# A change to a kernel

A Trainium2 kernel in raw Bass. Each change is traced through the code before it is run; then its result is given, and at the end why.

## The inputs

From the reference program:

~~~python
kernel_name = 'mk_seq_postln_d1_jaxref_r4_7abe9d'
_drawn_inputs = setup_inputs
def setup_inputs(seed: int=0):
    np.random.seed(seed)
    _w = jnp.asarray
    def _L0_attn_setup():
        import math
        import jax, jax.numpy as jnp
        import numpy as np
        B, T, D_MODEL, N_HEADS = (2, 512, 256, 16)
        HEAD_DIM = D_MODEL // N_HEADS
        def _alibi_slopes(n_heads: int) -> np.ndarray:
            def pow2(n):
                start = 2.0 ** (-(8.0 / n))
                return [start * start ** i for i in range(n)]
            if math.log2(n_heads).is_integer():
                s = pow2(n_heads)
            else:
                cp = 2 ** math.floor(math.log2(n_heads))
                base = pow2(cp)
                extra = pow2(2 * cp)[1::2]
                s = base + extra[:n_heads - cp]
            return np.asarray(s, dtype=np.float32)
        SLOPES = jnp.asarray(_alibi_slopes(N_HEADS))
        key = jax.random.key(seed)
        k1, k2, k3 = jax.random.split(key, 3)
        x = jax.random.normal(k1, (B, T, D_MODEL), dtype=jnp.float32)
        Wqkv = jax.random.normal(k2, (D_MODEL, 3 * D_MODEL), dtype=jnp.float32) * 0.02
        Wout = jax.random.normal(k3, (D_MODEL, D_MODEL), dtype=jnp.float32) * 0.02
        return {'x': x, 'Wqkv': Wqkv, 'Wout': Wout}
    _L0_attn_in = _L0_attn_setup()
    def _L0_ffn_setup():
        import jax, jax.numpy as jnp
        import numpy as np
        DIM = 256
        HIDDEN = 768
        SCALE = 1.0 / 127.0
        def _dequant(w_int, dtype):
            return w_int.astype(dtype) * jnp.asarray(SCALE, dtype)
        key = jax.random.key(seed)
        k_x, k_g, k_u, k_d = jax.random.split(key, 4)
        x = jax.random.normal(k_x, (4, 512, DIM), dtype=jnp.float32)
        w_gate = jax.random.randint(k_g, (HIDDEN, DIM), -127, 128, dtype=jnp.int32)
        w_up = jax.random.randint(k_u, (HIDDEN, DIM), -127, 128, dtype=jnp.int32)
        w_down = jax.random.randint(k_d, (DIM, HIDDEN), -127, 128, dtype=jnp.int32)
        return {'x': x, 'w_gate': w_gate, 'w_up': w_up, 'w_down': w_down}
    _L0_ffn_in = _L0_ffn_setup()
    _d = {'L0_attn_x': _L0_attn_in['x'], 'L0_attn_Wqkv': _L0_attn_in['Wqkv'], 'L0_attn_Wout': _L0_attn_in['Wout'], 'L0_ffn_w_gate': _L0_ffn_in['w_gate'], 'L0_ffn_w_up': _L0_ffn_in['w_up'], 'L0_ffn_w_down': _L0_ffn_in['w_down']}
    _x0 = _d['L0_attn_x']
    _d['L0_attn_x'] = jax.random.normal(jax.random.fold_in(jax.random.key(seed), 1), (32, 512, 256), dtype=_x0.dtype)
    del _x0
    return _d
def setup_inputs(seed=0):
    import zlib
    import numpy as np
    out = dict(_drawn_inputs(seed))
    spreads = {}
    factors = {}
    for name, (base, spread) in spreads.items():
        noise = np.random.default_rng([zlib.crc32(name.encode()), seed]).standard_normal(out[name].shape)
        drawn = base * np.exp(spread * noise) if base else spread * noise
        out[name] = jnp.asarray(drawn.astype(out[name].dtype))
    for name, factor in factors.items():
        out[name] = (out[name] * factor).astype(out[name].dtype)
    return out
~~~

## The kernel

This version passes the check below. Parts that the changes do not touch are left out, as marked.

~~~python
from contextlib import ExitStack
import numpy as np
import concourse.bass as bass
from concourse import mybir
F32 = mybir.dt.float32
F32R = mybir.dt.float32r
BF16 = mybir.dt.bfloat16
I32 = mybir.dt.int32
ALU = mybir.AluOpType
ACT = mybir.ActivationFunctionType
AX = mybir.AxisListType
P = 128
HALF = P // 2
HEADS, HEAD_DIM = 16, 16
UNIT_HEADS = P // HEAD_DIM
UNIT_PAIRS = UNIT_HEADS // 2
GROUP = 4
BANK, BANKS = 512, 8
TILES = 5
SPLIT_ROWS = 3 * HEAD_DIM
ALIBI_ROWS, COARSE_ROWS, MAX_ROWS = 4, 10, 2
PASS1_ROWS = SPLIT_ROWS + ALIBI_ROWS
MAX_ROW = HALF - MAX_ROWS
MASKED = -1.5e38
COARSELY_MASKED = -2.0 ** 100
EPS = 1e-5
W_SCALE = float(np.float32(1.0 / 127.0))
QB2_PARTS, QB0, QB1, QB3, QB2 = 0, 3, 4, 5, 6
MAX_PLANES = 7
PV_PARTS = ((0, 1), (1, 4))
S, F, V = "scores", "first", "pv"
NORM_BEHIND = 4
ATTENTION = ((S, 0), (F, 0), (S, 1), (F, 1), (S, 2), (F, 2), (V, -2, 1, 0), (S, 3), (F, 3), (F, 4), (S, 4), (V, -2, 1, 1),
             (F, 5), (S, 5), (F, 6), (S, 6), (F, 7), (V, -1, 0, 0), (V, -1, 0, 1), (S, 7), (F, 8), (S, 8), (F, 9), (S, 9))
H_BUFFERS = 4
def alibi_slopes():
    start = 2.0 ** (-(8.0 / HEADS))
    return np.asarray([start * start ** i for i in range(HEADS)], dtype=np.float32)
def constants(tokens, scale):
# ... lines 40 to 43 left out
    ones = np.ones(tokens, np.float32)
    rows = np.zeros((ALIBI_ROWS + COARSE_ROWS + MAX_ROWS, 2, HEADS, tokens), np.float32)
    stretch = np.arange(tokens) // -(-tokens // COARSE_ROWS)
    for h in range(HEADS):
        rows[0, 0, h], rows[0, 1, h] = slope_hi[h] * ones, position
        rows[1, 0, h], rows[1, 1, h] = slope_lo[h] * ones, position
        rows[2, 0, h], rows[2, 1, h] = position, -slope_hi[h] * ones
        rows[3, 0, h], rows[3, 1, h] = position, -slope_lo[h] * ones
        for s in range(COARSE_ROWS):
            rows[4 + s, 0, h] = stretch == s
            rows[4 + s, 1, h] = np.where(stretch > s, np.float32(COARSELY_MASKED), np.float32(0))
        rows[14, 1, h] = rows[15, 1, h] = -ones
    identity = np.eye(P, dtype=np.float32)
    stair = np.where(np.arange(HALF)[None, :] > np.arange(HALF)[:, None], np.float32(MASKED), np.float32(0)).astype(np.float32)
    stair[HALF - 1] = MASKED
    turned = np.zeros((2, HALF, P), np.float32)
    turned[0, :, :HALF] = turned[1, :, :HALF] = turned[1, :, HALF:] = np.eye(HALF)
    turned[:, HALF - 1, :] = 0
    turned[1, HALF - 1, :HALF] = 1
    planes = [turned[0], turned[1], np.concatenate([stair, stair], 1)]
    return rows, np.stack([identity] + [np.concatenate([table, table]) for table in planes], 1)
class Plan:
    def __init__(self, batches):
        self.batches, self.units = batches, 2 * batches
        self.order, self.norms_due = [], []
        self.banks, self.before = {}, {}
        self.user, self.used = [None] * BANKS, list(range(-BANKS, 0))
        for w in range(-2, self.units + 5):
            self.attention(w)
            self.rest(w)
    def add(self, *step):
        self.order.append(step)
    def occupy(self, step, banks):
        self.banks[step] = banks
        self.before[step] = list(dict.fromkeys(self.user[i] for i in banks if self.user[i] is not None))
        for i in banks:
            self.user[i], self.used[i] = step, len(self.order)
        self.add(*step)
    def resume(self, step, earlier):
        self.banks[step] = self.banks[earlier]
        for i in self.banks[step]:
            self.user[i], self.used[i] = step, len(self.order)
        self.add(*step)
    def norms(self):
        for step in self.norms_due:
            self.add(*step)
        self.norms_due = []
    def take(self, *step):
        self.occupy(step, [min(range(BANKS), key=lambda i: self.used[i])])
    def by_age(self, pairs):
        return sorted(pairs, key=lambda i: max(self.used[2 * i:2 * i + 2]))
    def has(self, u):
        return 0 <= u < self.units
    def attention(self, w):
        pairs = self.by_age(range(BANKS // 2))
        score_pairs, first_pairs = [pairs[0], pairs[2]], [pairs[1], pairs[3]]
        held = None
        for what, k, *rest in ATTENTION:
            if what == F and self.has(w):
                pair = first_pairs[k % 2]
                self.occupy(("first", w, k), [2 * pair, 2 * pair + 1])
                self.add("row_max", w, k)
            elif what == S and self.has(w - 1):
                pair = next(p for p in self.by_age(score_pairs) if p != held)
                self.occupy(("scores", w - 1, k), [2 * pair, 2 * pair + 1])
                self.add("exp", w - 1, k)
                self.add("select", w - 1, k)
                if k == NORM_BEHIND:
                    self.norms()
            elif what == V and self.has(w + k):
                u, (g, part) = w + k, rest
                if part == 0:
                    held = self.by_age(score_pairs)[0]
                    self.occupy(("pv", u, g, 0), [2 * held])
                else:
                    self.resume(("pv", u, g, 1), ("pv", u, g, 0))
                    self.add("pv_copy", u, g)
                    self.add("send", u, g)
                    if g == 1:
                        self.add("fetch", u)
                    held = None
        self.norms()
        if self.has(w):
            self.add("combine", w)
    def split(self, *step):
        self.take(*step)
        self.add("split_hi", *step)
        self.add("split_lo", *step)
    def transposed(self, what, n):
        for c in range(2):
            self.split(what, n, c)
    def project(self, u, side):
        if self.has(u):
            self.split("project", u, side)
            if side == 1:
                self.add("spread", u)
    def values(self, b, t0):
        self.take("values", b, t0)
        self.add("values_out", b, t0)
    def max_row(self, u):
        if self.has(u):
            self.split("max_row", u)
            self.add("store_max", u)
    def project_out(self, b, t0):
        self.take("out", b, t0)
        self.add("residual1", b, t0)
    def gate_up(self, b, part, tiles):
        for m in tiles:
            self.take("gate_up", b, part, m)
            self.add("tanh", b, part, m)
            self.add("silu", b, part, m)
            if m > 0:
                self.add("split_h", b, part, m - 1)
    def down(self, b, part):
        self.add("split_h", b, part, 5)
        self.take("down", b, part)
        self.add("residual2", b, part)
        self.add("norm2", b, part)
    def rest(self, w):
        k, part = w // 2, 1 - w % 2
        ffn = k - 2 - part
        has_ffn = 0 <= ffn < self.batches
        has_out = part == 1 and 0 <= k - 2 < self.batches
        if self.has(w + 1):
            self.add("gather", w + 1)
        if self.has(w - 3):
            self.add("divide", w - 3)
        if part == 0:
            if has_ffn:
                self.transposed("x1", ffn)
            self.project(w + 2, 0)
            if w == -1:
                self.ffn_weights()
            self.max_row(w)
        if has_ffn:
            self.gate_up(ffn, part, range(0, 2))
        if self.has(w - 3):
            self.add("attn_hi", w - 3)
            self.add("attn_lo", w - 3)
        if part == 1:
            self.max_row(w)
        if self.has(w - 2):
            self.add("recip", w - 2)
            self.add("send_recip", w - 2)
        if part == 0 and 0 <= k - 1 < self.batches:
            self.add("load_residual", k - 1)
        if has_ffn:
            self.gate_up(ffn, part, range(2, 3))
        if part == 1 and 0 <= k + 1 < self.batches:
            self.transposed("x", k + 1)
            if k + 2 < self.batches:
                self.add("load_x", k + 2)
        if has_ffn:
            self.gate_up(ffn, part, range(3, 4))
        if has_out:
            self.project_out(k - 2, 0)
            self.project_out(k - 2, 2)
        if has_ffn:
            self.gate_up(ffn, part, range(4, 6))
        if has_out:
            self.add("norm1", k - 2, 0)
            self.norms_due.append(("norm1", k - 2, 2))
        if part == 1:
            self.project(w + 2, 0)
        if has_ffn:
            self.down(ffn, part)
        self.project(w + 2, 1)
        if part == 0 and 0 <= k + 1 < self.batches:
            self.values(k + 1, 0)
            self.values(k + 1, 2)
        if self.has(w - 2):
            self.add("fetch_recip", w - 2)
    def ffn_weights(self):
        self.add("as_float")
        for which, tiles, parts in ((0, 2, 6), (1, 2, 6), (2, 6, 2)):
            for c in range(tiles):
                for r0 in range(0, parts, 4):
                    self.take("weight", which, c, r0)
                    self.add("weight_out", which, c, r0)
def tally(order, *kinds):
    return {step: i + 1 for i, step in enumerate(s for s in order if s[0] in kinds)}
class Once:
    def __init__(self, engine):
        self.engine, self.reached = engine, {}
    def wait_ge(self, sem, value):
        if value > self.reached.get(sem.name, 0):
            self.reached[sem.name] = value
            self.engine.wait_ge(sem, value)
def build(nc, x, w_qkv, w_out, w_gate, w_up, w_down, edge_rows, squares, out):
    batches, tokens, dim = x.shape
    hidden = w_gate.shape[0]
    blocks = tokens // P
    kd = dim // P
    kh = hidden // P
    scale = HEAD_DIM ** -0.5
    units = batches * 2
    half_tokens = tokens // 2
    assert tokens == BANK and HEADS == 2 * UNIT_HEADS and kd == 2 and blocks == 4 and kh == 6
    plan = Plan(batches)
    order = plan.order
    n_work = tally(order, "x", "x1", "project", "values", "max_row", "out", "gate_up", "down", "weight")
    n_first, n_row_max, n_combine = tally(order, "first"), tally(order, "row_max"), tally(order, "combine")
    n_scores, n_exp, n_select, n_pv = tally(order, "scores"), tally(order, "exp"), tally(order, "select"), tally(order, "pv")
    n_hi, n_lo = tally(order, "split_hi"), tally(order, "split_lo")
    n_values, n_pv_copy = tally(order, "values_out"), tally(order, "pv_copy")
    n_recip, n_divide, n_attn_hi, n_attn_lo = tally(order, "recip"), tally(order, "divide"), tally(order, "attn_hi"), tally(order, "attn_lo")
    n_tanh, n_silu, n_split_h = tally(order, "tanh"), tally(order, "silu"), tally(order, "split_h")
    n_weight = tally(order, "weight_out")
    n_residual1, n_residual2 = tally(order, "residual1"), tally(order, "residual2")
    n_norm1, n_norm2 = tally(order, "norm1"), tally(order, "norm2")
    weights_turned = len(n_weight)
    with ExitStack() as ctx:
        def sb(name, shape, dt=F32):
            return ctx.enter_context(nc.sbuf_tensor(name, shape, dt))
        def ps(name, shape, dt=F32):
            return ctx.enter_context(nc.psum_tensor(name, shape, dt))
        def sem(name):
            return ctx.enter_context(nc.semaphore(name))
# ... lines 262 to 268 left out
        q_rows = [sb(f"q_rows{i}", [P, UNIT_PAIRS, tokens], F32R) for i in range(2)]
# ... lines 270 to 276 left out
        max_hi, max_lo = sb("max_hi", [UNIT_HEADS, tokens], F32R), sb("max_lo", [UNIT_HEADS, tokens], F32R)
# ... lines 278 to 284 left out
        x1t_hi, x1t_lo = sb("x1t_hi", [P, kd, tokens], F32R), sb("x1t_lo", [P, kd, tokens], F32R)
        stats1, moments1 = sb("stats1", [P, blocks, 6]), sb("moments1", [P, blocks, 2])
        stats2, moments2 = sb("stats2", [P, 2, 6]), [sb(f"moments2_{i}", [P, 2, 2]) for i in range(2)]
        var1, mean1, rstd1 = sb("var1", [P, blocks]), sb("mean1", [P, blocks]), sb("rstd1", [P, blocks])
# ... lines 289 to 292 left out
        bounce = nc.dram_tensor("bounce", [2, 4, HEAD_DIM, UNIT_PAIRS, 2, tokens], F32, kind="Internal").ap()
        pv_bounce = nc.dram_tensor("pv_bounce", [2, 2, GROUP, 2, HEAD_DIM, tokens], F32, kind="Internal").ap()
        recip_bounce = nc.dram_tensor("recip_bounce", [2, UNIT_HEADS, tokens], F32, kind="Internal").ap()
        edge_copy = nc.dram_tensor("edge_copy", list(edge_rows.shape), F32, kind="Internal").ap()
        pairs = [ps(f"pair{i}", [P, 2, BANK]) for i in range(BANKS // 2)]
        def bank_of(step):
            i = plan.banks[step][0]
            return pairs[i // 2][:, i % 2, :]
        def pair_of(step):
            return pairs[plan.banks[step][0] // 2]
# ... lines 303 to 305 left out
        s_bounced = [sem(f"s_bounced{i}") for i in range(2)]
        s_max_stored = [sem(f"s_max_stored{i}") for i in range(2)]
        s_sent = [[sem(f"s_sent{i}{g}") for g in range(2)] for i in range(2)]
        s_fetched = [sem(f"s_fetched{i}") for i in range(2)]
        s_recip_sent = [sem(f"s_recip_sent{i}") for i in range(2)]
        s_recip_fetched = [sem(f"s_recip_fetched{i}") for i in range(2)]
        s_result_out = [sem(f"s_result_out{i}") for i in range(2)]
        s_work, s_first, s_scores, s_pv = sem("s_work"), sem("s_first"), sem("s_scores"), sem("s_pv")
        s_hi, s_values, s_exp, s_pv_copy, s_tanh, s_weight = (sem(n) for n in ("s_hi", "s_values", "s_exp", "s_pv_copy", "s_tanh", "s_weight"))
        s_lo, s_row_max, s_combine, s_recip, s_divide = (sem(n) for n in ("s_lo", "s_row_max", "s_combine", "s_recip", "s_divide"))
        s_attn_hi, s_attn_lo = sem("s_attn_hi"), sem("s_attn_lo")
        s_silu_half, s_silu, s_ready, s_split_w, s_float = (sem(n) for n in ("s_silu_half", "s_silu", "s_ready", "s_split_w", "s_float"))
        s_residual1, s_stats1, s_moments1 = sem("s_residual1"), sem("s_stats1"), sem("s_moments1")
        s_residual2, s_stats2, s_moments2 = sem("s_residual2"), sem("s_stats2"), sem("s_moments2")
        s_select, s_h_hi, s_split_h = sem("s_select"), sem("s_h_hi"), sem("s_split_h")
        s_var1, s_rstd1, s_norm1, s_var2, s_rstd2, s_norm2 = (sem(n) for n in ("s_var1", "s_rstd1", "s_norm1", "s_var2", "s_rstd2", "s_norm2"))
        edge_fills, gathers, stores = 8, 8, 4
        CONSTS_READY, SPLIT_W_READY, SPLIT_W_DONE, AS_FLOAT = 6, 2, 4, 3
        def flat(buffer, first, size):
            dims = " ".join("abc"[:len(buffer.shape) - 1])
            return buffer[:].rearrange(f"p {dims} -> p ({dims})")[:, first:first + size]
        raw_qkv = flat(probs[0], 0, kd * 3 * dim).rearrange("p (k n) -> p k n", k=kd)
        raw_out = flat(probs[0], kd * 3 * dim, kd * dim).rearrange("p (k n) -> p k n", k=kd)
        gate_f = flat(probs[1], 0, kh * dim).rearrange("p (t n) -> p t n", t=kh)
        up_f = flat(probs[1], kh * dim, kh * dim).rearrange("p (t n) -> p t n", t=kh)
        down_f = flat(probs[1], 2 * kh * dim, kd * hidden).rearrange("p (t n) -> p t n", t=kd)
        squares_sb = flat(x1[0], 0, 4 * P).rearrange("p (s n) -> p s n", n=P)
        split_tiles = {
            "x": lambda n, c: (P, xt_hi[:, c, :], xt_lo[:, c, :]),
            "x1": lambda n, c: (P, x1t_hi[:, c, :], x1t_lo[:, c, :]),
            "project": lambda u, side: (P, staged_hi[:, side, :], staged_lo[:, side, :]),
            "max_row": lambda u: (UNIT_HEADS, max_hi[:, :], max_lo[:, :]),
        }
        def bank_emptied(step):
            if step[0] == "values":
                return s_values, n_values[("values_out",) + step[1:]]
            if step[0] == "out":
                return s_residual1, n_residual1[("residual1",) + step[1:]]
            if step[0] == "gate_up":
                return s_silu, n_silu[("silu",) + step[1:]]
            if step[0] == "down":
                return s_residual2, n_residual2[("residual2",) + step[1:]]
            if step[0] == "weight":
# ... lines 349 to 353 left out
            if step[0] == "scores":
                return s_exp, n_exp[("exp",) + step[1:]]
            return s_lo, n_lo[("split_lo",) + step]
        block = ctx.enter_context(nc.Block())
        @block.sync
        def _(sync):
            e = Once(sync)
            sync.dma_start(x_sb[:, :, :], x[0].rearrange("(t p) d -> p t d", p=P)).then_inc(s_x, 16)
            sync.dma_start(squares_sb, squares).then_inc(s_const, 16)
            sync.dma_start(raw_qkv, w_qkv.rearrange("(k p) n -> p k n", p=P)).then_inc(s_weights[0], 16)
            sync.dma_start(edge_copy, edge_rows).then_inc(s_edge_copied, 16)
            sync.dma_start(raw_out, w_out.rearrange("(k p) n -> p k n", p=P)).then_inc(s_weights[0], 16)
            sync.dma_start(gate_f.bitcast(I32), w_gate.rearrange("(t p) n -> p t n", p=P)).then_inc(s_weights[1], 16)
            sync.dma_start(up_f.bitcast(I32), w_up.rearrange("(t p) n -> p t n", p=P)).then_inc(s_weights[1], 16)
            sync.dma_start(down_f.bitcast(I32), w_down.rearrange("(t p) n -> p t n", p=P)).then_inc(s_weights[1], 16)
            e.wait_ge(s_edge_copied, 16)
            for z in range(2):
                for rows, side in ((q_rows[z], 0), (k_rows[z], 1)):
                    for s in range(2):
                        sync.dma_start(rows[s * HALF + SPLIT_ROWS:(s + 1) * HALF, :, :].bitcast(F32),
                                       edge_copy[:, side, z * UNIT_HEADS + s:(z + 1) * UNIT_HEADS:2, :]).then_inc(s_edge, 16)
            for step in order:
                kind, key = step[0], step[1:]
                if kind == "load_x":
                    n, = key
                    e.wait_ge(s_work, n_work["x", n - 1, 1])
                    sync.dma_start(x_sb[:, :, :], x[n].rearrange("(t p) d -> p t d", p=P)).then_inc(s_x, 16)
                elif kind == "load_residual":
                    m, = key
                    if m >= 2:
                        e.wait_ge(s_residual2, n_residual2["residual2", m - 2, 1])
                    else:
                        e.wait_ge(s_ready, CONSTS_READY)
                    sync.dma_start(x1[m % 2][:, :, :], x[m].rearrange("(t p) d -> p t d", p=P)).then_inc(s_x1_in[m % 2], 16)
                elif kind == "spread":
                    u, = key
                    z = u % 2
                    e.wait_ge(s_hi, n_hi["split_hi", "project", u, 1])
                    e.wait_ge(s_lo, n_lo["split_lo", "project", u, 1])
                    if u >= 2:
                        e.wait_ge(s_gathered[z], (u // 2) * 16 * gathers)
                    for n, (source, side) in enumerate(((staged_hi, 0), (staged_lo, 0), (staged_hi, 1), (staged_lo, 1))):
                        sync.dma_start(bounce[z, n].rearrange("d p s t -> (p s) d t"), source[:, side, :].bitcast(F32)).then_inc(s_bounced[z], 16)
                elif kind == "gather":
                    u, = key
                    z = u % 2
                    e.wait_ge(s_edge, 16 * edge_fills)
                    e.wait_ge(s_bounced[z], (u // 2 + 1) * 16 * 4)
                    if u >= 2:
                        e.wait_ge(s_scores, n_scores["scores", u - 2, 2 * TILES - 1])
                    for s in range(2):
                        for rows, r0, n0, n in ((q_rows[z], 0, 0, 2), (k_rows[z], 0, 2, 1), (k_rows[z], 1, 2, 2), (q_rows[z], 2, 0, 1)):
                            r = s * HALF + r0 * HEAD_DIM
                            sync.dma_start(rows[r:r + n * HEAD_DIM, :, :].bitcast(F32),
                                           bounce[z, n0:n0 + n, :, :, s, :].rearrange("n d p t -> (n d) p t")).then_inc(s_gathered[z], 16)
                elif kind == "store_max":
                    u, = key
                    e.wait_ge(s_hi, n_hi["split_hi", "max_row", u])
                    e.wait_ge(s_lo, n_lo["split_lo", "max_row", u])
                    for r, source in enumerate((max_hi, max_lo)):
                        for s in range(2):
                            row = s * HALF + MAX_ROW + r
                            sync.dma_start(q_rows[u % 2][row:row + 1, :, :].bitcast(F32),
                                           source[s * UNIT_PAIRS:(s + 1) * UNIT_PAIRS, :].bitcast(F32)).then_inc(s_max_stored[u % 2], 16)
                elif kind == "send":
                    u, g = key
                    z = u % 2
                    e.wait_ge(s_pv_copy, n_pv_copy["pv_copy", u, g])
                    if u >= 2:
                        e.wait_ge(s_fetched[z], (u // 2) * 16 * 2)
                    sync.dma_start(pv_bounce[z, g].rearrange("h c d t -> (h c d) t"), pv_t[g][:, :]).then_inc(s_sent[z][g], 16)
                elif kind == "fetch":
                    u, = key
                    z = u % 2
                    for g in range(2):
                        e.wait_ge(s_sent[z][g], (u // 2 + 1) * 16)
                    if u >= 2:
                        e.wait_ge(s_attn_lo, n_attn_lo["attn_lo", u - 2])
                        e.wait_ge(s_recip, n_recip["recip", u - 2])
                    parts = pv_bounce[z].rearrange("g h c d t -> (g h) c d t")
                    sync.dma_start(sums[z][:, :], parts[:, 1, 0, :].rearrange("h (a n) -> h a n", n=sums[z].shape[1])).then_inc(s_fetched[z], 16)
                    sync.dma_start(attn[z][:, :], parts[:, 0, :, :]).then_inc(s_fetched[z], 16)
                elif kind == "send_recip":
                    u, = key
                    z = u % 2
                    e.wait_ge(s_recip, n_recip["recip", u])
                    if u >= 2:
                        e.wait_ge(s_recip_fetched[z], (u // 2) * 16)
                    sync.dma_start(recip_bounce[z].rearrange("h (a n) -> h a n", n=sums[z].shape[1]), small_recips[z][:, :]).then_inc(s_recip_sent[z], 16)
                elif kind == "fetch_recip":
                    u, = key
                    z = u % 2
                    e.wait_ge(s_recip_sent[z], (u // 2 + 1) * 16)
                    if u >= 2:
                        e.wait_ge(s_divide, n_divide["divide", u - 2])
                    r = recip_bounce[z]
                    wide = bass.AP(tensor=r.tensor, offset=r.offset, ap=[list(r.ap[0]), [0, HEAD_DIM], list(r.ap[1])])
                    sync.dma_start(recips[z][:, :], wide).then_inc(s_recip_fetched[z], 16)
                elif kind == "norm2":
                    b, part = key
                    e.wait_ge(s_norm2, 2 * n_norm2[step])
                    sync.dma_start(out[b, part * 2 * P:(part + 1) * 2 * P, :].rearrange("(t p) d -> p t d", p=P),
                                   result[part][:, :, :]).then_inc(s_result_out[part], 16)
            for part in range(2):
                sync.wait_ge(s_result_out[part], 16 * batches)
        @block.tensor
        def _(tensor):
            e = Once(tensor)
            def mm(o, lhs, rhs, start, stop, **kw):
                return tensor.matmul(o, lhs, rhs, start=start, stop=stop, skip_group_check=True, **kw)
            def turn(o, i):
                return tensor.transpose(o, i, ident[0:i.shape[0], 0:i.shape[0]])
            def both(o, lhs, rhs, start, stop):
                for s in range(2):
                    made = mm(o(s), lhs(s * HALF), rhs(s * HALF), start, stop, tile_position=(s * HALF, 0))
                return made
            for step in order:
# ... lines 471 to 473 left out
                if kind in ("x", "x1"):
                    n, c = key
                    bank = bank_of(step)
                    if kind == "x":
                        e.wait_ge(s_ready, CONSTS_READY)
                        e.wait_ge(s_x, 16 * (n + 1))
                        source = x_sb
                    else:
                        e.wait_ge(s_norm1, blocks * (n + 1))
                        source = x1[n % 2]
                    for t in range(blocks):
                        made = turn(bank[:, t * P:(t + 1) * P], source[:, t, c * P:(c + 1) * P])
                    made.then_inc(s_work, 1)
                elif kind == "project":
                    u, side = key
                    bank = bank_of(step)
                    col = side * dim + (u % 2) * P
                    e.wait_ge(s_lo, n_lo["split_lo", "x", u // 2, 1])
                    e.wait_ge(s_split_w, SPLIT_W_DONE)
                    terms = [(w, xx, c) for w, xx in ((wqkv_hi, xt_hi), (wqkv_hi, xt_lo), (wqkv_lo, xt_hi)) for c in range(kd)]
# ... lines 494 to 496 left out
                elif kind == "values":
                    b, t0 = key
                    bank = bank_of(step)
                    e.wait_ge(s_lo, n_lo["split_lo", "x", b, 1])
                    e.wait_ge(s_split_w, SPLIT_W_DONE)
                    terms = [(w, xx, c) for w, xx in ((wqkv_hi, xt_hi), (wqkv_lo, xt_hi), (wqkv_hi, xt_lo)) for c in range(kd)]
# ... lines 503 to 507 left out
                elif kind == "first":
# ... lines 509 to 511 left out
                    g, tile = i // TILES, i % TILES
                    e.wait_ge(s_gathered[u % 2], (u // 2 + 1) * 16 * gathers)
                    def rows(buffer, p, c0, n):
                        return lambda r: buffer[r:r + PASS1_ROWS, p, c0:c0 + n]
                    halves = pair[:, :, :].rearrange("p s (b c n) -> p s b c n", b=blocks, c=2)
# ... lines 517 to 543 left out
                elif kind == "scores":
# ... lines 545 to 547 left out
                    g, tile = i // TILES, i % TILES
                    e.wait_ge(s_max_stored[u % 2], (u // 2 + 1) * 16 * stores)
                    def block_rows(p, j, c0):
                        return both(lambda s: pair[:, s, c0:c0 + tokens - j * P], lambda r: k[r:r + HALF, p, j * P:(j + 1) * P],
                                    lambda r: q[r:r + HALF, p, j * P:tokens], True, True)
# ... lines 553 to 589 left out
                elif kind == "gate_up":
                    b, part, m = key
                    bank = bank_of(step)
                    cols = slice(part * half_tokens, (part + 1) * half_tokens)
                    e.wait_ge(s_lo, n_lo["split_lo", "x1", b, 1])
                    e.wait_ge(s_weight, weights_turned)
                    for g, w in enumerate((wgate_t, wup_t)):
# ... lines 597 to 619 left out
        def _(scalar):
            e = Once(scalar)
            for step in order:
                kind, key = step[0], step[1:]
                if kind == "split_hi":
                    what, made_from = key[0], key
                    i = key[1]
                    rows, hi, lo = split_tiles[what](*key[1:])
                    bank = bank_of(made_from)
                    e.wait_ge(s_work, n_work[made_from])
                    if what == "x" and i >= 1:
                        e.wait_ge(s_work, n_work["values", i - 1, 2])
                        e.wait_ge(s_work, n_work["project", 2 * i - 1, 1])
                    if what == "project" and i >= 1:
                        e.wait_ge(s_bounced[(i - 1) % 2], ((i - 1) // 2 + 1) * 16 * 4)
                    if what == "x1" and i >= 1:
                        e.wait_ge(s_work, n_work["gate_up", i - 1, 1, kh - 1])
                    if what == "max_row" and i >= 1:
                        e.wait_ge(s_max_stored[(i - 1) % 2], ((i - 1) // 2 + 1) * 16 * stores)
                    scalar.activation(hi, bank[0:rows, :], ACT.Copy).then_inc(s_hi, 1)
                elif kind == "values_out":
                    b, t0 = key
                    bank = bank_of(("values", b, t0))
                    e.wait_ge(s_work, n_work["values", b, t0])
                    if b >= 2:
                        e.wait_ge(s_pv, n_pv["pv", 2 * b - 3, 1, 1])
                    scalar.activation(v_ones[b % 2][:, t0:t0 + 2, :, 0:HEAD_DIM],
                                      bank.rearrange("p (t h d) -> p t h d", t=2, d=HEAD_DIM), ACT.Copy).then_inc(s_values, 1)
                elif kind == "exp":
                    u, i = key
                    g, tile = i // TILES, i % TILES
                    pair = pair_of(("scores", u, i))
                    e.wait_ge(s_scores, n_scores["scores", u, i])
                    if u >= 1:
                        e.wait_ge(s_pv, n_pv["pv", u - 1, g, 1])
                    elif g == 0:
                        e.wait_ge(s_split_w, SPLIT_W_DONE)
                    else:
                        e.wait_ge(s_weight, weights_turned)
                    scalar.activation(probs[g][:, tile, :, :], pair[:, :, :], ACT.Exp, scale=scale).then_inc(s_exp, 1)
                elif kind == "pv_copy":
                    u, g = key
                    bank = bank_of(("pv", u, g, 1))
                    e.wait_ge(s_pv, n_pv["pv", u, g, 1])
                    if u >= 1:
                        e.wait_ge(s_sent[(u - 1) % 2][g], ((u - 1) // 2 + 1) * 16)
                    scalar.activation(pv_t[g][:, :], bank, ACT.Copy).then_inc(s_pv_copy, 1)
                elif kind == "attn_hi":
                    u, = key
                    e.wait_ge(s_divide, n_divide["divide", u])
                    if u >= 2:
                        e.wait_ge(s_work, n_work["out", u // 2 - 1, 2])
                    scalar.activation(attn_hi[:, u % 2, :], attn[u % 2][:, :], ACT.Copy).then_inc(s_attn_hi, 1)
                elif kind == "tanh":
                    b, part, m = key
                    i = n_tanh[step] - 1
# ... lines 676 to 680 left out
                elif kind == "split_h":
                    b, part, m = key
                    e.wait_ge(s_silu, n_silu["silu", b, part, m])
                    if (b, part) != (0, 0):
                        before = ("down", b, 0) if part else ("down", b - 1, 1)
                        e.wait_ge(s_work, n_work[before])
                    scalar.activation(h_hi[:, m, :], h_full[(n_split_h[step] - 1) % H_BUFFERS][:, :], ACT.Copy).then_inc(s_h_hi, 1)
# ... lines 688 to 695 left out
        def _(vector):
# ... lines 697 to 711 left out
            for step in order:
                kind, key = step[0], step[1:]
                if kind == "split_lo":
                    rows, hi, lo = split_tiles[key[0]](*key[1:])
                    bank = bank_of(key)
                    e.wait_ge(s_hi, n_hi[("split_hi",) + key])
                    vector.tensor_tensor(lo, bank[0:rows, :], hi.bitcast(F32), ALU.subtract).then_inc(s_lo, 1)
                elif kind == "row_max":
                    u, i = key
# ... lines 721 to 725 left out
                    if u >= 2:
                        e.wait_ge(s_work, n_work["max_row", u - 2])
                    if tile == 4:
                        vector.tensor_reduce(maxima[:, QB1, :, 2 * g:2 * g + 2], pair[:, :, :].rearrange("p s (a n) -> p s a n", a=2),
# ... lines 730 to 742 left out
                    u, = key
                    z = u % 2
                    e.wait_ge(s_fetched[z], (u // 2 + 1) * 16 * 2)
                    if u >= 2:
                        e.wait_ge(s_recip_sent[z], (u // 2) * 16)
                    vector.reciprocal(small_recips[z][:, :], sums[z][:, :]).then_inc(s_recip, 1)
                elif kind == "residual1":
                    b, t0 = key
                    bank = bank_of(("out", b, t0))
                    e.wait_ge(s_work, n_work["out", b, t0])
                    e.wait_ge(s_x1_in[b % 2], 16 * (b // 2 + 1))
                    if b >= 1:
                        e.wait_ge(s_norm1, 2 * n_norm1["norm1", b - 1, t0])
                    vector.tensor_tensor(x1[b % 2][:, t0:t0 + 2, :], bank.rearrange("p (t d) -> p t d", t=2),
                                         x1[b % 2][:, t0:t0 + 2, :], ALU.add).then_inc(s_residual1, 1)
                    e.wait_ge(s_residual1, n_residual1[step])
                    for t in range(t0, t0 + 2):
                        made = vector.bn_stats(stats1[:, t, :], x1[b % 2][:, t, :])
                    made.then_inc(s_stats1, 1)
                    e.wait_ge(s_stats1, n_residual1[step])
                    for t in range(t0, t0 + 2):
                        made = vector.bn_aggr(moments1[:, t, :], stats1[:, t, :])
                    made.then_inc(s_moments1, 1)
                elif kind == "silu":
                    b, part, m = key
                    z = (n_silu[step] - 1) % H_BUFFERS
                    bank = bank_of(("gate_up", b, part, m))
                    e.wait_ge(s_tanh, n_tanh["tanh", b, part, m])
                    vector.scalar_tensor_tensor(h_full[z][:, :], h_full[z][:, :], 1.0, bank[:, 0:half_tokens],
                                                ALU.add, ALU.mult).then_inc(s_silu_half, 1)
                    silu_halves += 1
                    e.wait_ge(s_silu_half, silu_halves)
                    vector.scalar_tensor_tensor(h_full[z][:, :], h_full[z][:, :], 0.5 * W_SCALE * W_SCALE,
                                                bank[:, half_tokens:2 * half_tokens], ALU.mult, ALU.mult).then_inc(s_silu, 1)
                elif kind == "residual2":
                    b, part = key
                    t0 = part * 2
                    bank = bank_of(("down", b, part))
                    e.wait_ge(s_work, n_work["down", b, part])
                    if b >= 1:
                        e.wait_ge(s_result_out[part], 16 * b)
                        e.wait_ge(s_norm2, 2 * n_norm2["norm2", b - 1, part])
                    vector.scalar_tensor_tensor(result[part][:, :, :], bank.rearrange("p (t d) -> p t d", t=2), W_SCALE,
                                                x1[b % 2][:, t0:t0 + 2, :], ALU.mult, ALU.add).then_inc(s_residual2, 1)
                    e.wait_ge(s_residual2, n_residual2[step])
                    for t in range(2):
# ... lines 789 to 800 left out
        def _(pool):
            e = Once(pool)
            for step in order:
# ... lines 804 to 834 left out
                elif kind == "norm1":
                    b, t0 = key
                    n, half = n_norm1[step], slice(t0, t0 + 2)
                    e.wait_ge(s_moments1, n_residual1["residual1", b, t0])
                    pool.tensor_scalar(var1[:, half], moments1[:, half, 1], EPS, 1.0, ALU.add, ALU.mult).then_inc(s_var1, 1)
                    pool.tensor_scalar(mean1[:, half], moments1[:, half, 0], -1.0, 0.0, ALU.mult, ALU.add).then_inc(s_var1, 1)
                    e.wait_ge(s_var1, 2 * n)
                    pool.tensor_tensor(rstd1[:, half], var1[:, half], minus_half[:, :], ALU.pow).then_inc(s_rstd1, 1)
                    e.wait_ge(s_rstd1, n)
# ... lines 844 to 846 left out
                elif kind == "norm2":
# ... lines 848 to 855 left out
                    for t in range(2):
                        pool.tensor_scalar(result[part][:, t, :], result[part][:, t, :], mean2[:, t:t + 1],
                                           rstd2[:, t:t + 1], ALU.add, ALU.mult).then_inc(s_norm2, 1)
_INS = ["L0_attn_x", "L0_attn_Wqkv", "L0_attn_Wout", "L0_ffn_w_gate", "L0_ffn_w_up", "L0_ffn_w_down"]
def kernel(**inputs):
# ... lines 861 to 866 left out
    for name, a in named:
        arrays[name] = a
        args.append(nc.dram_tensor(name, a.shape, mybir.dt.from_np(a.dtype), kind="ExternalInput").ap())
    out = nc.dram_tensor("out", inputs["L0_attn_x"].shape, F32, kind="ExternalOutput").ap()
# ... lines 871 to 873 left out
~~~

## The check

Each version is built for the chip and then run in the instruction-level simulator with its race detector on. The run must end, and the outputs must be finite and agree with the reference within bounds. A version can fail by a data race, a semaphore race, a deadlock, NaN or inf, wrong values, a read of memory that it has not written, or a refusal by the build. The simulator fills memory that was never written with NaN and refuses most reads of bytes that still belong to an earlier tile. The race detector takes semaphore waits and drains, with what follows from them, as order. Queue order serves between TensorE's matmuls and transposes, except in the row-tile case below; on another engine it does not order a compute instruction's write after an earlier compute instruction's read, whatever the distance. It also counts as data races, when nothing orders them, two engines on one PSUM bank and 32-partition quadrant, reads included; two matmuls from different row tiles of one tiling mode into one bank and quadrant; and two Pool instructions in which different Q7 cores both read or both write the same 16 partitions, the cores being counted from each operand's start partition. A wait on an engine's compute instruction covers its earlier compute instructions. Most reads of SBUF or PSUM bytes last written under another tensor's name are refused, padding included.

## Change 1, to the kernel above

~~~diff
--- before.py
+++ after.py
@@ -71,6 +71,7 @@
         for w in range(-2, self.units + 5):
             self.attention(w)
             self.rest(w)
+        self.norms()
     def add(self, *step):
         self.order.append(step)
     def occupy(self, step, banks):
@@ -143,7 +144,6 @@
     def max_row(self, u):
         if self.has(u):
             self.split("max_row", u)
-            self.add("store_max", u)
     def project_out(self, b, t0):
         self.take("out", b, t0)
         self.add("residual1", b, t0)
@@ -189,6 +189,8 @@
             self.add("load_residual", k - 1)
         if has_ffn:
             self.gate_up(ffn, part, range(2, 3))
+        if self.has(w):
+            self.add("store_max", w)
         if part == 1 and 0 <= k + 1 < self.batches:
             self.transposed("x", k + 1)
             if k + 2 < self.batches:
@@ -200,17 +202,21 @@
             self.project_out(k - 2, 2)
         if has_ffn:
             self.gate_up(ffn, part, range(4, 6))
+        if part == 1:
+            self.project(w + 2, 0)
+        elif 0 <= k + 1 < self.batches:
+            self.values(k + 1, 0)
+            self.values(k + 1, 2)
+        if has_out:
+            self.add("stats1", k - 2, 0)
+            self.add("stats1", k - 2, 2)
+        if has_ffn:
+            self.down(ffn, part)
+            self.norms_due.append(("store_out", ffn, part))
         if has_out:
             self.add("norm1", k - 2, 0)
             self.norms_due.append(("norm1", k - 2, 2))
-        if part == 1:
-            self.project(w + 2, 0)
-        if has_ffn:
-            self.down(ffn, part)
         self.project(w + 2, 1)
-        if part == 0 and 0 <= k + 1 < self.batches:
-            self.values(k + 1, 0)
-            self.values(k + 1, 2)
         if self.has(w - 2):
             self.add("fetch_recip", w - 2)
     def ffn_weights(self):
@@ -319,7 +325,7 @@
         s_residual2, s_stats2, s_moments2 = sem("s_residual2"), sem("s_stats2"), sem("s_moments2")
         s_select, s_h_hi, s_split_h = sem("s_select"), sem("s_h_hi"), sem("s_split_h")
         s_var1, s_rstd1, s_norm1, s_var2, s_rstd2, s_norm2 = (sem(n) for n in ("s_var1", "s_rstd1", "s_norm1", "s_var2", "s_rstd2", "s_norm2"))
-        edge_fills, gathers, stores = 8, 8, 4
+        edge_fills, gathers, stores = 8, 8, 2
         CONSTS_READY, SPLIT_W_READY, SPLIT_W_DONE, AS_FLOAT = 6, 2, 4, 3
         def flat(buffer, first, size):
             dims = " ".join("abc"[:len(buffer.shape) - 1])
@@ -406,15 +412,6 @@
                             r = s * HALF + r0 * HEAD_DIM
                             sync.dma_start(rows[r:r + n * HEAD_DIM, :, :].bitcast(F32),
                                            bounce[z, n0:n0 + n, :, :, s, :].rearrange("n d p t -> (n d) p t")).then_inc(s_gathered[z], 16)
-                elif kind == "store_max":
-                    u, = key
-                    e.wait_ge(s_hi, n_hi["split_hi", "max_row", u])
-                    e.wait_ge(s_lo, n_lo["split_lo", "max_row", u])
-                    for r, source in enumerate((max_hi, max_lo)):
-                        for s in range(2):
-                            row = s * HALF + MAX_ROW + r
-                            sync.dma_start(q_rows[u % 2][row:row + 1, :, :].bitcast(F32),
-                                           source[s * UNIT_PAIRS:(s + 1) * UNIT_PAIRS, :].bitcast(F32)).then_inc(s_max_stored[u % 2], 16)
                 elif kind == "send":
                     u, g = key
                     z = u % 2
@@ -449,9 +446,9 @@
                     r = recip_bounce[z]
                     wide = bass.AP(tensor=r.tensor, offset=r.offset, ap=[list(r.ap[0]), [0, HEAD_DIM], list(r.ap[1])])
                     sync.dma_start(recips[z][:, :], wide).then_inc(s_recip_fetched[z], 16)
-                elif kind == "norm2":
+                elif kind == "store_out":
                     b, part = key
-                    e.wait_ge(s_norm2, 2 * n_norm2[step])
+                    e.wait_ge(s_norm2, 2 * n_norm2["norm2", b, part])
                     sync.dma_start(out[b, part * 2 * P:(part + 1) * 2 * P, :].rearrange("(t p) d -> p t d", p=P),
                                    result[part][:, :, :]).then_inc(s_result_out[part], 16)
             for part in range(2):
@@ -657,6 +654,13 @@
                     else:
                         e.wait_ge(s_weight, weights_turned)
                     scalar.activation(probs[g][:, tile, :, :], pair[:, :, :], ACT.Exp, scale=scale).then_inc(s_exp, 1)
+                elif kind == "store_max":
+                    u, = key
+                    e.wait_ge(s_hi, n_hi["split_hi", "max_row", u])
+                    e.wait_ge(s_lo, n_lo["split_lo", "max_row", u])
+                    for r, source in enumerate((max_hi, max_lo)):
+                        rows = q_rows[u % 2][MAX_ROW + r::HALF, :, :].bitcast(F32)
+                        scalar.dma_start(rows, source[:, :].bitcast(F32)).then_inc(s_max_stored[u % 2], 16)
                 elif kind == "pv_copy":
                     u, g = key
                     bank = bank_of(("pv", u, g, 1))
@@ -755,11 +759,15 @@
                         e.wait_ge(s_norm1, 2 * n_norm1["norm1", b - 1, t0])
                     vector.tensor_tensor(x1[b % 2][:, t0:t0 + 2, :], bank.rearrange("p (t d) -> p t d", t=2),
                                          x1[b % 2][:, t0:t0 + 2, :], ALU.add).then_inc(s_residual1, 1)
-                    e.wait_ge(s_residual1, n_residual1[step])
+                elif kind == "stats1":
+                    b, t0 = key
+                    e.wait_ge(s_residual1, n_residual1["residual1", b, t0])
+                    if b >= 1:
+                        e.wait_ge(s_var1, 2 * n_norm1["norm1", b - 1, t0])
                     for t in range(t0, t0 + 2):
                         made = vector.bn_stats(stats1[:, t, :], x1[b % 2][:, t, :])
                     made.then_inc(s_stats1, 1)
-                    e.wait_ge(s_stats1, n_residual1[step])
+                    e.wait_ge(s_stats1, n_residual1["residual1", b, t0])
                     for t in range(t0, t0 + 2):
                         made = vector.bn_aggr(moments1[:, t, :], stats1[:, t, :])
                     made.then_inc(s_moments1, 1)
~~~

### Trace

1. The hunks in order.
 - `Plan.__init__`: a last `self.norms()`.
 - `max_row`: loses its `store_max` step.
 - `rest`: gains `store_max` under `has(w)`, after gate_up tile 2.
 - `rest` again: `values` and `project(w+2, 0)` come before `down`; new steps `stats1` and `store_out`; norm1 comes after `down`.
 - `stores` goes from 4 to 2.
 - sync loses `store_max`; its `norm2` branch becomes `store_out`.
 - scalar gains `store_max`: two DMAs from max_hi/max_lo to `q_rows[u % 2]`, semaphore s_max_stored.
 - vector: `residual1` is cut in two; the second half, `stats1`, also waits on s_var1.

2. Final flush. `range(-2, units+5)` ends at w = 2B+4: even, part 1, k = B+2, ffn = k-2-1 = B-1. That last trip appends ("store_out", B-1, 1), and no later `attention` would flush it; the added `self.norms()` does. (B-1, 0) is queued at w = 2B+3 and flushed in `attention(2B+4)`, whose own closing `self.norms()` runs even without scores. Each part therefore gets B stores, and `sync.wait_ge(s_result_out[part], 16 * batches)` is reachable.

3. Shapes of the new DMA. `q_rows[u % 2][MAX_ROW + r::HALF, :, :]` with MAX_ROW = 62 picks rows 62 and 126 for r = 0, and 63 and 127 for r = 1: [2, 4, 512], 4096 elements. The source is [8, 512], 4096 elements. In flat order, source partitions 0..3 fill row 62 and 4..7 fill row 126, just as the removed loop did with `s * HALF + MAX_ROW + r` and `source[s * UNIT_PAIRS:...]`. Does a stride of 64 partitions break a rule? The Trainium skill's DMA page says that the partition is taken from dim 0 alone and later dims step inside the row. Here the step of 64 is in dim 0 and the later dims stay inside the row; the source too has partitions only in dim 0. Unequal ranks with equal counts already occur ([1, 4, 512] against [4, 512]; `attn[z]` against an [8, 16, 512] view). Both sides are F32, so there is no cast, which a DMA from ACT could not do.

4. Count of s_max_stored. Two DMAs of 16 make 32 per unit and `16 * stores` = 32. Scores of u = 0 wait for 32 on semaphore 0, u = 2 for 64; a middle unit u = 10 waits for 192. split_hi of max_row i waits for `((i-1)//2+1)*32` on the other semaphore. Can increments of u+2 fill u's count? Before store_max(u+2), scalar has run split_hi of max_row u+1, which waits for u's full count, and tensor's wait for u is passed once scalar sees s_scores of u in `exp`. That count is unambiguous.

5. Reads of max_hi and max_lo. max_hi is written by ACT, so issue order alone would not do; the branch waits on s_hi for its own split and on s_lo for vector's. Overwriting: split_hi of max_row u+1 waits for s_max_stored of u, and split_lo waits for that split_hi, so both sources are released.

6. Write of the q_rows maximum rows after old readers. Sync used to be covered by its gather wait on scores u-2. What covers scalar? Scores u-2 run in `attention(u-1)`; `exp(u-2, 9)` on scalar waits for `n_scores["scores", u-2, 9]`, before rest(u). Example: store_max(2) follows exp(0, 9), from attention(1). The edge fill also writes rows 48..63 and 112..127: max_row(u) depends on `first`, which waits for s_gathered, and gather waited `s_edge, 16 * edge_fills`; scalar gets that through s_work. The middle of the link, combine, is left out, but max_row has to come from row_max of this unit. `first` reads only 52 rows from 0 and 64, so rows 62, 63, 126 and 127 are untouched by it, and gather writes rows 0..47 of each half.

7. Could scalar block? It now waits for split_lo of max_row(w), listed earlier in the same `rest(w)` for both parts. Scores(w) run in attention(w+1), after store_max(w). Every wait points back in `order`, so no cycle is formed.

8. `values` moved. At w = 2k+1 it serves b = k+1, whose x was split at w = 2k. First trip: w = -1, b = 0, x split at w = -2. values_out waits for pv(2b-3, 1, 1): with u = 2k-1 that runs in attention(2k+1), before this rest. The next x split, i = k+2 at w = 2k+2, waits both for values(i-1, 2) and project(2i-1, 1); both lie at w = 2i-3, so their swapped order does not matter. Banks are reassigned by `take`, with `before` recomputed from the new order; bank_emptied is partly left out, but its printed arms cover values, out, gate_up, down, scores and the splits. No accumulation is held open in `rest`.

9. `stats1` counting. Steps run residual1(b,0), residual1(b,2), stats1(b,0), stats1(b,2), so s_stats1 and s_moments1 rise in the order that n_residual1 numbers. For b = 0: 1 and 2; for b = 5: 11 and 12. norm1's `e.wait_ge(s_moments1, n_residual1[...])` still means its own half. The reads of x1 follow `e.wait_ge(s_residual1, ...)`, and norm1's in-place write follows s_moments1, which follows s_stats1.

10. Overwrites in stats1/moments1. Is bn_stats of b ordered after bn_aggr of b-1, a write after a read on one engine? Vector waited s_norm1 for (b-1, t0) in residual1, and norm1 had waited s_moments1 first. moments1 is read by pool's two tensor_scalar, which bring s_var1 to 2n; the new wait `2 * n_norm1["norm1", b-1, t0]` covers both: for b = 1, t0 = 0, n = 1, value 2. Both releases are therefore explicit.

11. norm1 after `down`. At part 1, `down` is for batch k-3 and norm1 for k-2, hence opposite x1 buffers. Pool now runs norm2(k-3, 1) before norm1(k-2, 0); numbering within each kind is unchanged. transposed("x1", k-2) comes at w = 2k+1, after the flush of norm1(k-2, 2) in attention(2k+1), and waits `s_norm1, blocks * (n + 1)`. Order (0, then 2) is intact.

12. `store_out` deferral. result[part] is rewritten by residual2(b, part) two trips later, which waits `s_result_out[part], 16 * b`; the store of b-1 is flushed one trip after its norm2, so it precedes. Sync waits on pool's norm2, earlier in order. load_residual's x1 write still waits for residual2(m-2, 1), at w = 2m+2 before w = 2m+3.

13. Weighing. No open fault was met. The riskiest access is scalar's write of rows 62/63/126/127 in q_rows while scores of u-2 may read them; `e.wait_ge(s_scores, n_scores["scores", u, i])` in `exp` closes it. The remaining doubt is the builder's treatment of the [2, 4, 512] against [8, 512] copy, on which the Trainium skill does not say more. The forecast is a pass.

Verdict before the run: it passes the check (chance of passing: 86 in 100).

### Result

The version passed the check. It also gave the right result on a Trainium2 chip.

## Why change 1 passed

A near version deadlocked:

~~~text
DeadlockException: Deadlock detected!
simulate(): machine quiescent with 5 timeline(s) still parked — deadlock:
  Core 0: SP is stuck at I-35525 (UnconditionalBranch, just after kernel.py:450): s_result_out1 (Sem125) is 496 and must be >= 512. Everything found on this core that adds to it has run; SP I-2418 (DMACopy, kernel.py:450) is the last in program order.
  Core 0: PL is stuck at I-35539 (EventSemaphore, just after kernel.py:863): barrier_Pool_Activation_PE_DVE_SP_gather (Sem96) is 3 and must be >= 4. SP I-35536 (Drain, just after kernel.py:450) would add 1, but comes 1 instruction after I-35525, where SP is stuck.
[cut]
~~~

From that version to this one:

~~~diff
--- before.py
+++ after.py
@@ -72,4 +72,5 @@
             self.attention(w)
             self.rest(w)
+        self.norms()
     def add(self, *step):
         self.order.append(step)
@@ -144,5 +145,4 @@
         if self.has(u):
             self.split("max_row", u)
-            self.add("store_max", u)
     def project_out(self, b, t0):
         self.take("out", b, t0)
@@ -190,4 +190,6 @@
         if has_ffn:
             self.gate_up(ffn, part, range(2, 3))
+        if self.has(w):
+            self.add("store_max", w)
         if part == 1 and 0 <= k + 1 < self.batches:
             self.transposed("x", k + 1)
~~~

The weakest place is the output store. `store_out` no longer runs with `norm2`; it is queued by `self.norms_due.append(("store_out", ffn, part))` and issued only when `norms()` next runs, inside a later `attention`.

With 32 batches, units = 64 and the last trip of `range(-2, self.units + 5)` is w = 68: k = 34, part = 1, ffn = 31. That trip queues ("store_out", 31, 1) in `rest`, after its own `attention` has already flushed. The added `self.norms()` after the loop puts the step in `order`.

Without it, sync issues 31 stores of part 1, giving 31 × 16 = 496, while `sync.wait_ge(s_result_out[part], 16 * batches)` asks for 512. The near version's message prints these two values for `s_result_out1` and says that everything adding to it has run. The part 0 wait comes earlier in that loop and was passed: ("store_out", 31, 0) is queued at w = 67 and flushed in `attention(68)`. Pool is parked at the end barrier because SP never arrives.

The deciding rule comes from the code and the message: a wait needs every increment that it counts to be issued. The near diff also moves `store_max`; the message does not involve that move.

The trace in hindsight. The forecast was right. Step 2 decided it: it found that the last trip's `store_out` has no later `attention` to flush it and that the added call does. The near version's 496 against 512 confirms this.

Step 6 rested partly on the left-out `combine` lines and step 8 on `bank_emptied`, partly left out. The doubt kept in step 13, the [2, 4, 512] against [8, 512] copy, is settled: the build and simulator accepted it, and the separate chip run gave the right result.

To carry over. When a step that increments a semaphore is moved into a deferred list, check that the list is flushed after the loop's last trip, by comparing the increments issued with the final wait.
